# A change to a kernel

A Trainium2 kernel in raw Bass. Each change is traced through the code before it is run; then its result is given, and at the end why.

## The inputs

From the reference program:

~~~python
kernel_name = 'mk_flamingo_gated_d2_seqx_r8_72f58e'
~~~

The reference program's inputs, by name, type and shape:

~~~text
x: float32 [8, 128, 512]
ctx_4096: float32 [8, 128, 512]
mask_SxS2_bk0: bool [128, 128]
g_xattn: float32 [2]
g_ffn: float32 [2]
L0_ffn_lora_A: float32 [8, 16, 512]
L0_ffn_lora_B: float32 [8, 512, 16]
L0_ffn_W: float32 [512, 512]
L0_ffn_bias: float32 [512]
L0_ffn_lora_weights: float32 [8]
L1_xattn_w_q: float32 [512, 512]
L1_xattn_w_k: float32 [128, 512]
L1_xattn_w_v: float32 [128, 512]
L1_xattn_w_out: float32 [512, 512]
L1_ffn_A: float32 [64, 16, 512]
L1_ffn_B: float32 [64, 512, 16]
L1_ffn_Wr: float32 [64, 512]
~~~

## The kernel

This version passes the check below. Parts that the changes do not touch are left out, as marked.

~~~python
from contextlib import ExitStack
import numpy as np
import concourse.bass as bass
from concourse import mybir
F32 = mybir.dt.float32
BF16 = mybir.dt.bfloat16
F32R = mybir.dt.float32r
ALU = mybir.AluOpType
ACT = mybir.ActivationFunctionType
AX = mybir.AxisListType.X
B, S, D = 8, 128, 512
P = 128
C = D // P
PAIRS = B // 2
EPS = 1e-5
DELAYS = 9
TAKEN = -2.0 ** 127
HALF = S // 2
STAND_IN = -1.5 * 2.0 ** 127
FILL = 7
SETS = 3
PICKS = 3 * C + 1
HEADS, GROUPS, DH = 32, 8, 16
HPG = HEADS // GROUPS
PAIRS_G = GROUPS // 2
VW = DH + 1
SLOTS = (0, 1, 0), (0, 0, 1)
TOP_ROW = 3 * 32
STACK = TOP_ROW + 4
EXPERTS, TOPK, RANK = 64, 16, 16
KR = EXPERTS * RANK
KC = KR // P
def transform_matrices():
# ... lines 34 to 39 left out
    sin[HALF] = 0.0
    fa = np.where(re[:, None], cos, -sin)
    w = np.where((k == 0) | (k == HALF), 1.0, 2.0)[:, None] / S
    g1 = np.where(re[:, None], w * cos, -w * sin)
    g2 = np.where(re[:, None], w * sin, w * cos)
    h1 = 0.5 * np.where(re[:, None], w * cos, w * sin)
    h2 = 0.5 * np.where(re[:, None], -w * sin, w * cos)
    h2[0, :] = 0.5
    hr = r < HALF
# ... lines 49 to 52 left out
    less_last[:, S - 1] -= 1.0
    fo = np.where(hr[:, None], oc, -os)
    j1 = (1.0 / S) * np.where(hr[:, None], oc, os)
    j2 = (1.0 / S) * np.where(hr[:, None], -os, oc)
    return {"FA": fa.T, "FL": (fo @ less_last).T, "FO": fo.T,
            "G1": g1, "G2": g2, "H1": h1, "H2": h2, "J1": j1, "J2": j2, "ID": np.eye(S)}
MATS = list(transform_matrices())
def flamingo_kernel(nc, x, ctx_in, mask, mask_t, gates, w_base, lora_a, lora_b, lora_w, bias, wq, wk, wv, wo,
                    moe_a, moe_b, w_router, mats, parity, out):
    with ExitStack() as st:
        def sb(name, shape, dt=F32):
            return st.enter_context(nc.sbuf_tensor(name, shape, dt))
        def sem(name):
            return st.enter_context(nc.semaphore(name))
        def sems(name):
            return [sem(f"{name}{u}") for u in (0, 1)]
        X = sb("X", [P, B, D])
# ... lines 70 to 78 left out
        WQ = sb("WQ", [P, 2, C, D], F32R)
        WK = sb("WK", [P, 2, C, P], F32R)
        WV = sb("WV", [P, 2, C, P], F32R)
        WO = sb("WO", [P, 2, C, D], F32R)
# ... lines 83 to 92 left out
        def sb1(name, shape, dt=F32):
            return early.enter_context(nc.sbuf_tensor(name, shape, dt))
        M = sb1("M", [P, len(MATS), S])
# ... lines 96 to 100 left out
        LA = sb1("LA", [P, D])
        LB = sb1("LB", [P, D])
        lw = sb1("lw", [P, 2])
        BI = sb1("BI", [P, D])
# ... lines 105 to 122 left out
        MA = sb("MA", [P, 2, C, KR], F32R)
        MB = sb("MB", [P, 2, KC, D], F32R)
        WR = sb("WR", [P, 2, C, EXPERTS], F32R)
# ... lines 126 to 130 left out
        kst = sb("kst", [P, 2, PAIRS_G, 2, S], F32R)
        vx = sb("vx", [P, 2, GROUPS, VW])
        xT3 = xT.rearrange("p u w c n -> p (u w c n)").rearrange("p (c w u n) -> p c w u n", c=C, w=2, u=2)
        att, aT = xn, xT
        ET = sb("ET", [P, 4, HPG, S])
# ... lines 136 to 144 left out
        q_turn = nc.dram_tensor("q_turn", (P, 2, 2, HPG * S), F32, kind="Internal").ap()
        k_turn = nc.dram_tensor("k_turn", (P, 2, 2, 2 * S), F32, kind="Internal").ap()
        bank = st.enter_context(nc.psum_tensor("bank", [P, 8, D], F32))
# ... lines 148 to 165 left out
        picked, neg_top, less8 = (sem(n) for n in ("picked", "neg_top", "less8"))
        exp_kept, vals_sub, vals_exp = (sem(n) for n in ("exp_kept", "vals_sub", "vals_exp"))
        exp_c, summed, w_built = (sem(n) for n in ("exp_c", "summed", "w_built"))
        wt_mm, wt_out, we_mm, wo_mm, we_out, inv_mm = (sem(n) for n in ("wt_mm", "wt_out", "we_mm", "wo_mm", "we_out", "inv_mm"))
        even_prod, odd_prod = sem("even_prod"), sem("odd_prod")
        lora_mm, lora_folded, w0_high, w0_low = (sem(n) for n in ("lora_mm", "lora_folded", "w0_high", "w0_low"))
        x_bias = sem("x_bias")
        xT_mm = [sem(f"xT_mm{p}") for p in range(4)]
        xT_high = [sem(f"xT_high{p}") for p in range(4)]
        xT_low = [sem(f"xT_low{p}") for p in range(4)]
        y_mm = sem("y_mm")
        cT_high, cT_low, q_mm, q_high, q_low, k_mm, v_mm, k_set, k_high, k_low, v_set = (
            sem(n) for n in ("cT_high", "cT_low", "q_mm", "q_high", "q_low", "k_mm", "v_mm", "k_set", "k_high", "k_low", "v_set"))
        ones_set = sem("ones_set")
        stacked, maxima_in = sems("stacked"), sems("maxima_in")
        q_away, k_away = sem("q_away"), sem("k_away")
        score_mm, row_max, mT_mm, mT_high, mT_low = (sem(n) for n in ("score_mm", "row_max", "mT_mm", "mT_high", "mT_low"))
        less_mm, probs, av_mm = (sem(n) for n in ("less_mm", "probs", "av_mm"))
        inv_den, att_set, aT_mm, aT_high, aT_low, o_mm = (
            sem(n) for n in ("inv_den", "att_set", "aT_mm", "aT_high", "aT_low", "o_mm"))
        r_mm, h_mm, r_top, r_less, r_top2, r_less2, r_neg, r_exp, r_kept, r_sum, r_inv, gate_set = (
            sem(n) for n in ("r_mm", "h_mm", "r_top", "r_less", "r_top2", "r_less2", "r_neg", "r_exp",
                             "r_kept", "r_sum", "r_inv", "gate_set"))
        hg_set, hT_mm, hT_high, hT_low, e_mm, stored = (
            sem(n) for n in ("hg_set", "hT_mm", "hT_high", "hT_low", "e_mm", "stored"))
        attn_weights = (wq, WQ), (wk, WK), (wv, WV), (wo, WO)
        N_ATTN = len(attn_weights)
        staged = [(w_router, WR, None, 1.0)]
        staged += [(moe_a[:, c:c + 2, :], MA[:, :, c:c + 2, :], None, 1.0) for c in range(0, C, 2)]
        staged += [(moe_b[:, c:c + 4, :], MB[:, :, c:c + 4, :], 3, 2.0) for c in range(0, KC, 4)]
        FIRST = {4: (("c", 0), ("c", 1), ("x", 0), ("x", 1)), 5: (("k", 0), ("q", 0), ("q", 1)), 6: (("v", 1),), 7: ()}
        DELAYED_BANK, EVEN_BANK, ODD_BANK = 0, 1, 2
        CORR_BANK = 4, 3
        TURN_BANK, CYC_BANK, HALF_BANK = 5, 6, 7
        LORA_BANK = CYC_BANK, HALF_BANK, CYC_BANK, HALF_BANK
        LEAD = 3
        RING, INPUT_BANK, LESS_RING, AV_BANK, SPARE = (0, 1), 2, (3, 4), (5, 6), 7
        TURNED_MAX = INPUT_BANK, SPARE
        STEPS = 2 * GROUPS
        MAX_BANKS = 8
        MAX_RING = *RING, *LESS_RING
        def max_bank(u, n):
            if u == 0 or n < MAX_FIRST:
                return bank[:, MAX_RING[n % 4], :]
            return bank[:, RING[n % 2], :]
        MAX_FIRST = 4
        MAX_STEPS = 0, 1
        MAX_TURN = 3
        AHEAD = {1: ("c", 0), 3: ("x", 0), 4: ("c", 1), 5: ("x", 1), 7: ("q", 0), 9: ("q", 1), 11: ("k", 0), 13: ("v", 1)}
        AHEAD_BANK = {("x", 0): INPUT_BANK, ("x", 1): INPUT_BANK, ("c", 0): INPUT_BANK, ("c", 1): INPUT_BANK,
                      ("q", 0): RING[0], ("q", 1): RING[1], ("k", 0): INPUT_BANK, ("v", 1): RING[1]}
        FIRST_BANK = {**AHEAD_BANK, ("c", 1): RING[1], ("x", 0): RING[0], ("x", 1): LESS_RING[0]}
        def input_bank(pair, item, n):
            first = isinstance(pair, int) and pair == 0
            return bank[:, (FIRST_BANK if first else AHEAD_BANK)[item, n], :]
        block = st.enter_context(nc.Block())
        @block.sync
        def _(sp):
            for u in (0, 1):
                for p in range(4):
                    sp.sem_inc(x_new[p][u], 1)
            def rows_in(b):
                sp.dma_start(X[:, b, :], x[b]).then_inc(x_in[b], 16)
            def context_in(b):
                if b >= 2:
                    sp.wait_ge(half_mm, b - 1)
                sp.dma_start(ctx_s[:, b % 2, :], ctx_in[b % B]).then_inc(ctx_ld[b % 2], 16)
            def both_halves(b):
                v = b % SETS
                sp.wait_ge(cyc_out, 2 * b + 2)
                sp.dma_start(B1s[v][HALF + 1:S], B1s[v][1:HALF]).then_inc(cyc_twice[b % 2], 16)
                sp.dma_start(B2s[v][1:HALF], B2s[v][HALF + 1:S]).then_inc(cyc_twice[b % 2], 16)
                sp.dma_start(B2s[v][0:1], ctx_in[b, S - 1:S]).then_inc(cyc_twice[b % 2], 16)
                sp.wait_ge(half_out, 2 * b + 2)
                sp.dma_start(C1s[v][HALF:S], C1s[v][0:HALF]).then_inc(half_twice[b % 2], 16)
                sp.dma_start(C2s[v][0:HALF], C2s[v][HALF:S]).then_inc(half_twice[b % 2], 16)
            sp.dma_start(M[:, 0:2, :], mats[:, 0:2, :]).then_inc(mats_in, 16)
            context_in(0)
            rows_in(0)
            rows_in(1)
            context_in(1)
            sp.dma_start(M[:, 2:, :], mats[:, 2:, :]).then_inc(rest_in, 16)
# ... lines 248 to 266 left out
            def stack(pair, after_group):
                def keys_away():
                    sp.wait_ge(k_low, pair + 1)
                    sp.dma_start(k_turn, kp[:].rearrange("p w u e n -> p w u (e n)").bitcast(F32)).then_inc(k_away, 16)
                if not after_group:
                    keys_away()
                sp.wait_ge(q_low, 2 * pair + 2)
                sp.dma_start(q_turn, qp[:].rearrange("p w u j n -> p w u (j n)").bitcast(F32)).then_inc(q_away, 16)
                if after_group:
# ... lines 276 to 288 left out
            def maxima(i, u):
                sp.wait_ge(mT_low, 2 * i + u + 1)
                for e in (0, 1):
                    for part in (0, 1):
                        row = TOP_ROW + 2 * e + part
                        sp.dma_start(qst[row:row + 1, u, :, :].rearrange("p r (j n) -> p (r j) n", j=HPG).bitcast(F32),
                                     mT[16 * e:16 * e + 16, u, part, :].bitcast(F32)).then_inc(maxima_in[u], 16)
            stack(0, None)
            maxima(0, 0)
            with sp.Fori(0, PAIRS - 1) as i:
# ... lines 299 to 311 left out
        def _(pool):
# ... lines 313 to 318 left out
            def inverse_std(p, b, u):
                pool.wait_ge(stats_done[p], b + 1)
                pool.wait_ge(consts_set, 4)
                g.tensor_tensor(rstd[:, bass.ds(b, 1)], stats[:, b, 1:2], neg_half[:], ALU.pow).then_inc(rstd_done[p], 1)
            def normalise_early(b):
                inverse_std(0, b, b % 2)
                pool.wait_ge(rstd_done[0], b + 1)
                pool.wait_ge(a_mm, b - 1)
                g.tensor_scalar(xn[:, b % 2, :], X[:, b, :], stats[:, b, 0:1], rstd[:, b:b + 1],
                                ALU.subtract, ALU.mult).then_inc(normed[0], 1)
            def correlation_products(b):
                pool.wait_ge(x_spec_out, b - 1)
                pool.wait_ge(cyc_twice[b % 2], 48 * (b // 2) + 48)
                pool.wait_ge(corr_mm, b - 1)
                for n, Bs in enumerate((B1s, B2s)):
                    g.tensor_tensor(corr_terms[:, b % 2, n, :], x_spec[:, b % 2, :], Bs[b % SETS], ALU.mult).then_inc(corr_prod, 1)
            def even_products(b):
                pool.wait_ge(we_out, b + 1)
                if b:
                    pool.wait_ge(inv_mm, b)
                for n, Bs in enumerate((B1s, B2s)):
                    g.tensor_tensor(delay_terms[:, n, :], even_s[:], Bs[b % SETS], ALU.mult).then_inc(even_prod, 1)
            def attention_split(n):
                parts = attn_weights[n][1]
                pool.wait_ge(attn_high, n + 1)
                g.tensor_tensor(parts[:, 1], raw_attn[n], parts[:, 0].bitcast(F32), ALU.subtract).then_inc(raw_split, 1)
            def base_low(c):
                pool.wait_ge(w0_high, c + 1)
                g.tensor_tensor(W0p[:, 1, c, :], W0[:, c, :], W0p[:, 0, c, :].bitcast(F32), ALU.subtract).then_inc(w0_low, 1)
# ... lines 348 to 353 left out
            def split(n):
# ... lines 355 to 358 left out
                pool.dma_start(w, src).then_inc(raw_in, 16)
                scales = sum(x[2] is not None for x in staged[:n])
                pool.wait_ge(raw_in, 16 * (n + 1))
                if gate is not None:
                    g.tensor_scalar(w, w, tg[:, gate:gate + 1], factor, ALU.mult, ALU.mult).then_inc(raw_scaled, 1)
                    pool.wait_ge(raw_scaled, scales + 1)
# ... lines 365 to 410 left out
        def _(act):
# ... lines 412 to 416 left out
            def copy(dst, src):
                return a.activation(dst, src, ACT.Copy)
            def context_spectra(b):
                v = b % SETS
                act.wait_ge(cyc_mm, b + 1)
                if b >= SETS:
                    act.wait_ge(even_prod, 2 * (b - SETS) + 2)
                copy(B1s[v][0:HALF + 1], bank[0:HALF + 1, CYC_BANK, :]).then_inc(cyc_out, 1)
                copy(B2s[v][HALF:S], bank[HALF:S, CYC_BANK, :]).then_inc(cyc_out, 1)
                act.wait_ge(half_mm, b + 1)
                if b >= SETS:
                    act.wait_ge(odd_prod, 2 * (b - SETS) + 2)
                copy(C1s[v][0:HALF], bank[0:HALF, HALF_BANK, :]).then_inc(half_out, 1)
                copy(C2s[v][HALF:S], bank[HALF:S, HALF_BANK, :]).then_inc(half_out, 1)
            def rows_spectrum(b):
                act.wait_ge(a_mm, b + 1)
                if b >= 4:
                    act.wait_ge(corr_prod, 2 * (b - 3))
                copy(x_spec[:, b % 2, :], bank[:, TURN_BANK, :]).then_inc(x_spec_out, 1)
            def exponentials(b):
                u = b % 2
                act.wait_ge(neg_top, b + 1)
                act.wait_ge(less8, C * b + C)
                if b >= 2:
                    act.wait_ge(exp_kept, b - 1)
                for c in range(C):
                    a.activation(expc[:, u, c, :], bank[:, CORR_BANK[u], c * S:(c + 1) * S], ACT.Exp,
                                 bias=ntop[:, u, c:c + 1]).then_inc(exp_c, 1)
            def top_exponentials(b):
                act.wait_ge(vals_sub, b + 1)
                a.activation(vals[:, b % 2, :, :], vals[:, b % 2, :, :], ACT.Exp).then_inc(vals_exp, 1)
            def weights_turned(b):
                act.wait_ge(wt_mm, b + 1)
                if b >= 2:
                    act.wait_ge(wo_mm, b - 1)
                copy(wT[:, b % 2, :], bank[:, TURN_BANK, :]).then_inc(wt_out, 1)
            def even_spectrum(b):
                act.wait_ge(we_mm, b + 1)
                if b:
                    act.wait_ge(even_prod, 2 * b)
                copy(even_s[:], bank[:, EVEN_BANK, :]).then_inc(we_out, 1)
# ... lines 458 to 463 left out
            for b in range(B):
# ... lines 465 to 479 left out
                if b == 6:
# ... lines 481 to 483 left out
                    for n, (_, parts) in enumerate(attn_weights):
                        copy(parts[:, 0], raw_attn[n]).then_inc(attn_high, 1)
            def ahead_high(pair, item, n):
                o = input_bank(pair, item, n)
                if item == "x":
# ... lines 489 to 493 left out
                elif item == "q":
                    act.wait_ge(q_mm, 2 * pair + n + 1)
                    for u in (0, 1):
                        copy(qp[:, 0, u, 2 * n:2 * n + 2, :],
                             o.rearrange("p (j u n) -> p j u n", j=2, u=2)[:, :, u, :]).then_inc(q_high, 1)
                elif item == "k":
                    act.wait_ge(k_set, 2 * pair + 2)
                    copy(kp[:, 0, :, :, :], kf[:]).then_inc(k_high, 1)
            def turned_high(b, u):
                act.wait_ge(xT_mm[1], b + 1)
                copy(xT2[:, u, 0, :, :], bank[:, 6 + u, :]).then_inc(xT_high[1], 1)
# ... lines 505 to 508 left out
            for b in range(B // 2, B):
                if b + 1 < B:
                    turned_high(b + 1, 1 - b % 2)
                for item in FIRST[b]:
                    ahead_high(0, *item)
            def experts_high(b, u):
                act.wait_ge(xT_mm[3], b + 1)
                copy(xT[:, u, 0, :, :], bank[:, 4 * u, :]).then_inc(xT_high[3], 1)
            def router_exp(b, u):
                act.wait_ge(r_neg, b + 1)
                act.wait_ge(r_less, b + 1)
                a.activation(re[:, u, :], bank[:, 4 * u + 1, 0:EXPERTS], ACT.Exp, bias=rs[:, u, 0:1]).then_inc(r_exp, 1)
            def minus_maxima(i, u):
                act.wait_ge(mT_mm, 2 * i + u + 1)
                a.activation(mT[:, u, 0, :], bank[0:HEADS, TURNED_MAX[u], 0:S], ACT.Copy, scale=-1.0).then_inc(mT_high, 1)
            def attention(i, ahead):
                for s in range(STEPS):
                    if s >= 4:
                        act.wait_ge(av_mm, STEPS * i + s - 3)
                    act.wait_ge(less_mm, STEPS * i + s + 1)
                    a.activation(ET[:, s % 4, :, :], bank[:, LESS_RING[s % 2], :], ACT.Exp,
                                 scale=DH ** -0.5).then_inc(probs, 1)
                    if s == MAX_TURN:
                        minus_maxima(i, 1)
                    if ahead and s in AHEAD:
                        ahead_high(i + 1, *AHEAD[s])
                    if s == 12:
                        act.wait_ge(aT_mm, 2 * i + 1)
                        copy(aT[:, 0, 0, :, :], bank[:, SPARE, :]).then_inc(aT_high, 1)
                if not ahead:
                    experts_high(0, 0)
                act.wait_ge(aT_mm, 2 * i + 2)
                copy(aT[:, 1, 0, :, :], bank[:, SPARE, :]).then_inc(aT_high, 1)
                if ahead:
                    minus_maxima(i + 1, 0)
                else:
                    router_exp(0, 0)
                    experts_high(1, 1)
# ... lines 547 to 550 left out
            def turned_gated_high(b, u):
                for q in (0, 1):
                    act.wait_ge(hT_mm, 2 * b + q + 1)
                    copy(hT[u][:, 0, 4 * q:4 * q + 4, :], bank[:, 4 * u + q, :]).then_inc(hT_high, 1)
# ... lines 555 to 564 left out
        def _(dve):
            v = nc.vector
            def settle():
                v.memset(tick[:], 0.0)
            def token_stats(p, b, u):
                settle()
                v.bn_stats(bn[:, u, :], X[:, b, :]).then_inc(bn_done[p], 1)
                dve.wait_ge(bn_done[p], b + 1)
                settle()
                v.bn_aggr(mv[:, u, :], bn[:, u, :]).then_inc(mv_done[p], 1)
                dve.wait_ge(mv_done[p], b + 1)
                v.tensor_tensor(stats[:, b, :], mv[:, u, :], zero_eps[:], ALU.add).then_inc(stats_done[p], 1)
            def low(dst, whole, high):
                return v.tensor_tensor(dst, whole, high.bitcast(F32), ALU.subtract)
            def normalise(p, b, u):
                dve.wait_ge(rstd_done[p], b + 1)
                v.tensor_scalar((xn2 if p == 1 else xn)[:, u, :], X[:, b, :], stats[:, b, 0:1], rstd[:, bass.ds(b, 1)],
                                ALU.subtract, ALU.mult).then_inc(normed[p], 1)
            dve.wait_ge(consts_set, 4)
            def first_stats(b):
                dve.wait_ge(x_in[b], 16)
                v.bn_stats(bn[:, b % 2, :], X[:, b, :]).then_inc(bn_done[0], 1)
                dve.wait_ge(bn_done[0], b + 1)
                v.bn_aggr(mv[:, b % 2, :], bn[:, b % 2, :]).then_inc(mv_done[0], 1)
                dve.wait_ge(mv_done[0], b + 1)
                v.tensor_tensor(stats[:, b, :], mv[:, b % 2, :], zero_eps[:], ALU.add).then_inc(stats_done[0], 1)
            def first_products(b):
                dve.wait_ge(a_mm, b + 1)
                dve.wait_ge(cyc_twice[b], 48)
                for n, Bs in enumerate((B1s, B2s)):
                    v.tensor_tensor(corr_terms[:, b, n, :], bank[:, TURN_BANK, :], Bs[b], ALU.mult).then_inc(first_prod, 1)
            def pick_eight(b):
                u = b % 2
                corr = bank[:, CORR_BANK[u], :].rearrange("p (c s) -> p c s", c=C)
                dve.wait_ge(corr_mm, b + 1)
                settle()
                for c in range(C):
                    v.max(top16[:, u, c, 0:8], corr[:, c, :]).then_inc(picked, 1)
                dve.wait_ge(picked, PICKS * b + C)
                v.tensor_scalar(ntop[:, u, :], top16[:, u, :, 0], -1.0, None, ALU.mult).then_inc(neg_top, 1)
                for c in range(C):
                    v.match_replace(less[:, 0, c, 0:S], top16[:, u, c, 0:8], corr[:, c, :], TAKEN).then_inc(less8, 1)
# ... lines 607 to 634 left out
            def odd_products(b):
                dve.wait_ge(wo_mm, b + 1)
                dve.wait_ge(half_twice[b % 2], 32 * (b // 2) + 32)
                if b:
                    dve.wait_ge(inv_mm, b)
                for n, Cs in enumerate((C1s, C2s)):
                    v.tensor_tensor(delay_terms[:, 2 + n, :], bank[:, ODD_BANK, :], Cs[b % SETS], ALU.mult).then_inc(odd_prod, 1)
            def add_delayed(b):
                u = b % 2
                dve.wait_ge(inv_mm, b + 1)
                v.scalar_tensor_tensor(X[:, b, :], bank[:, DELAYED_BANK, :], tg[:, 0:1], X[:, b, :],
                                       ALU.mult, ALU.add).then_inc(x_new[0][u], 1)
                dve.wait_ge(x_new[0][u], b // 2 + 2)
                token_stats(1, b, u)
            def fold(c):
                dve.wait_ge(scaled, 3)
                dve.wait_ge(lora_mm, c + 1)
                v.tensor_tensor(W0[:, c, :], bank[:, LORA_BANK[c], :], W0[:, c, :], ALU.add).then_inc(lora_folded, 1)
# ... lines 653 to 685 left out
            v.tensor_scalar(never[:], mask_u8[:], 0.0, TAKEN, ALU.is_equal, ALU.mult).then_inc(ready_bf, 1)
            def turned_low(b, u):
                dve.wait_ge(xT_high[1], b + 1)
                low(xT2[:, u, 1, :, :], bank[:, 6 + u, :], xT2[:, u, 0, :, :]).then_inc(xT_low[1], 1)
            def add_feed_forward(b, u, i):
                dve.wait_ge(x_bias, b + 1)
                dve.wait_ge(y_mm, b + 1)
                v.tensor_tensor(X[:, b, :], bank[:, 4 + u, :], x_plus_bias[u], ALU.add).then_inc(x_new[1][u], 1)
                dve.wait_ge(x_new[1][u], i + 2)
                token_stats(2, b, u)
            def ahead_low(pair, item, n):
                o = input_bank(pair, item, n)
                if item == "x":
                    dve.wait_ge(xT_high[2], 2 * pair + n + 1)
                    low(xT3[:, :, 1, n, :], o.rearrange("p (c n) -> p c n", c=C), xT3[:, :, 0, n, :]).then_inc(xT_low[2], 1)
                elif item == "c":
                    dve.wait_ge(cT_high, 2 * pair + n + 1)
                    low(cT[:, :, 1, n, :], o.rearrange("p (c n) -> p c n", c=C), cT[:, :, 0, n, :]).then_inc(cT_low, 1)
                elif item == "q":
                    dve.wait_ge(q_high, 4 * pair + 2 * n + 2)
                    js = slice(2 * n, 2 * n + 2)
                    for u in (0, 1):
                        last = low(qp[:, 1, u, js, :], o.rearrange("p (j u n) -> p j u n", j=2, u=2)[:, :, u, :],
                                   qp[:, 0, u, js, :])
                    last.then_inc(q_low, 1)
                elif item == "k":
                    dve.wait_ge(k_mm, pair + 1)
                    for e in (0, 1):
                        v.tensor_scalar(kf[:, :, e, :], o[:, 0:2 * S].rearrange("p (u n) -> p u n", u=2), par[:, e:e + 1], None,
                                        ALU.mult).then_inc(k_set, 1)
                    values(pair, 0)
                    dve.wait_ge(k_high, pair + 1)
                    low(kp[:, 1, :, :, :], kf[:], kp[:, 0, :, :, :]).then_inc(k_low, 1)
            def values(pair, u):
                dve.wait_ge(v_mm, 2 * pair + u + 1)
                v.tensor_copy(vx[:, u, :, 0:DH], bank[:, AHEAD_BANK["kv"[u], u], (2 + u) * S:(3 + u) * S]
                              .rearrange("p (g w) -> p g w", w=DH)).then_inc(v_set, 1)
            turned_low(0, 0)
            for u in (0, 1):
                v.memset(vx[:, u, :, DH:VW], 1.0).then_inc(ones_set, 1)
                for e in (0, 1):
                    rows = slice(TOP_ROW, STACK)
                    v.tensor_copy(kst[rows, u, :, e, :],
                                  par[rows, 2 + e:3 + e].unsqueeze(2).broadcast_to([4, PAIRS_G, S])).then_inc(ones_set, 1)
            with dve.Fori(0, PAIRS // 2) as i:
                for u in (0, 1):
                    b = 2 * i + u
                    turned_low(b + 1, 1 - u)
                    normalise(1, b + 2, u)
                    add_feed_forward(b, u, i)
            for u in (0, 1):
                normalise(2, u, u)
            for b in range(B // 2, B):
                if b + 1 < B:
                    turned_low(b + 1, 1 - b % 2)
                if b + 2 < B:
                    normalise(1, b + 2, b % 2)
                add_feed_forward(b, b % 2, b // 2)
                for item in FIRST[b]:
                    ahead_low(0, *item)
            values(0, 1)
            def experts_low(b, u):
                dve.wait_ge(xT_high[3], b + 1)
                low(xT[:, u, 1, :, :], bank[:, 4 * u, :], xT[:, u, 0, :, :]).then_inc(xT_low[3], 1)
            def choose_experts(b, u):
                s = bank[:, 4 * u + 1, 0:EXPERTS]
# ... lines 752 to 754 left out
                dve.wait_ge(r_top, b + 1)
                v.tensor_scalar(rs[:, u, 0:1], rt[:, u, 0, 0:1], -1.0, None, ALU.mult).then_inc(r_neg, 1)
                v.match_replace(rl[:, u, 0, :], rt[:, u, 0, :], s, TAKEN).then_inc(r_less, 1)
                dve.wait_ge(r_less, b + 1)
# ... lines 759 to 771 left out
                dve.wait_ge(r_inv, b + 1)
                v.tensor_scalar(G[:, u, :], rk[:, u, :], rs[:, u, 2:3], None, ALU.mult).then_inc(gate_set, 1)
                dve.wait_ge(gate_set, b + 1)
            def gated(b, u):
                for q in (0, 1):
                    dve.wait_ge(h_mm, 2 * b + q + 1)
                    v.tensor_tensor(hg[u][:, 32 * q:32 * q + 32, :],
                                    bank[:, 4 * u + 2 + q, :].rearrange("p (k r) -> p k r", r=RANK),
                                    G[:, u, 32 * q:32 * q + 32].unsqueeze(2).broadcast_to([P, 32, RANK]),
                                    ALU.mult).then_inc(hg_set, 1)
            def attended(b, u, half):
                m = bank[:, AV_BANK[half], 0:4 * HPG * VW].rearrange("p (h w) -> p h w", w=VW)
                dve.wait_ge(av_mm, GROUPS * b + 4 * half + 4)
                v.reciprocal(iden[:, half, :], m[:, :, DH]).then_inc(inv_den, 1)
                dve.wait_ge(inv_den, 2 * b + half + 1)
                o = att[:, u, half * 256:(half + 1) * 256].rearrange("p (h w) -> p h w", w=DH)
                v.tensor_tensor(o, m[:, :, 0:DH], iden[:, half, :].unsqueeze(2).broadcast_to([P, 4 * HPG, DH]),
                                ALU.mult).then_inc(att_set, 1)
            def attention_low(i, u):
                dve.wait_ge(aT_high, 2 * i + u + 1)
                low(aT[:, u, 1, :, :], bank[:, SPARE, :], aT[:, u, 0, :, :]).then_inc(aT_low, 1)
            def add_attention(i, u):
                b = 2 * i + u
                dve.wait_ge(o_mm, b + 1)
                v.tensor_tensor(X[:, b, :], bank[:, SPARE, :], X[:, b, :], ALU.add).then_inc(x_new[2][u], 1)
            def row_maxima(b, u, banks):
                for n in banks:
                    half, r = n // 4, n % 4
                    dve.wait_ge(score_mm, MAX_BANKS * b + n + 1)
                    v.reduce_max(mx[:, u, :, r, 2 * half:2 * half + 2].rearrange("p e j -> p j e"),
                                 max_bank(u, n).rearrange("p (j e s) -> p j e s", j=2, e=2), AX).then_inc(row_max, 1)
            def maxima_low(b, u):
                dve.wait_ge(mT_high, b + 1)
                v.scalar_tensor_tensor(mT[:, u, 1, :], bank[0:HEADS, TURNED_MAX[u], 0:S], -1.0, mT[:, u, 0, :].bitcast(F32),
                                       ALU.mult, ALU.subtract).then_inc(mT_low, 1)
            def attention(i, ahead):
# ... lines 808 to 811 left out
                for s in range(STEPS):
                    if s in MAX_STEPS:
                        row_maxima(2 * i + 1, 1, range(MAX_FIRST + 2 * s, MAX_FIRST + 2 * s + 2))
                    if s == MAX_TURN:
                        maxima_low(2 * i + 1, 1)
                    if ahead and s in AHEAD:
                        ahead_low(i + 1, *AHEAD[s])
                    if not ahead and s == 2:
                        for u in (0, 1):
                            token_stats(3, u, u)
# ... lines 822 to 825 left out
                    if s == 15:
                        add_attention(i, 0)
                        if not ahead:
                            normalise(3, 0, 0)
                attended(2 * i + 1, 1, 1)
                if not ahead:
                    experts_low(0, 0)
                if ahead:
                    values(i + 1, 1)
                    row_maxima(2 * i + 2, 0, (0, 1))
                attention_low(i, 1)
                if ahead:
                    row_maxima(2 * i + 2, 0, range(2, MAX_BANKS))
                else:
                    normalise(3, 1, 1)
                    choose_experts(0, 0)
                if ahead:
                    maxima_low(2 * i + 2, 0)
                add_attention(i, 1)
                if not ahead:
                    gated(0, 0)
                    experts_low(1, 1)
# ... lines 848 to 852 left out
            def turned_gated_low(b, u):
                for q in (0, 1):
                    dve.wait_ge(hT_high, 2 * b + q + 1)
                    low(hT[u][:, 1, 4 * q:4 * q + 4, :], bank[:, 4 * u + q, :], hT[u][:, 0, 4 * q:4 * q + 4, :]).then_inc(hT_low, 1)
            def add_experts(b, u):
                dve.wait_ge(e_mm, b + 1)
                v.tensor_tensor(X[:, b, :], bank[:, 4 * u + 2, :], X[:, b, :], ALU.add).then_inc(x_new[3][u], 1)
            def experts_step(b, u, last_steps=False):
                if not last_steps:
                    token_stats(3, b + 2, u)
                turned_gated_low(b, u)
                if not last_steps:
                    normalise(3, b + 2, u)
                choose_experts(b + 1, 1 - u)
                gated(b + 1, 1 - u)
                if not last_steps:
                    experts_low(b + 2, u)
                add_experts(b, u)
# ... lines 871 to 878 left out
        def _(pe):
            t = nc.tensor
            def mm(o, l, r, start=True, stop=True):
                return t.matmul(o, l, r, start=start, stop=stop)
            def mm3(o, l, r, start=True, stop=True):
                mm(o, l[0], r[0], start, False)
                mm(o, l[0], r[1], False, False)
                return mm(o, l[1], r[0], False, stop)
            def transposes(o, src):
                for c in range(C):
                    last = t.transpose(o[:, c * P:(c + 1) * P], src[:, c * P:(c + 1) * P], ident)
                return last
            pe.wait_ge(mats_in, 16)
            def context_spectra(b):
                c_in = ctx_s[:, b % 2, :]
                pe.wait_ge(ctx_ld[b % 2], 16 * (b // 2) + 16)
                if b:
                    pe.wait_ge(cyc_out, 2 * b)
                mm(bank[:, CYC_BANK, :], mat["FA"], c_in).then_inc(cyc_mm, 1)
                if b:
                    pe.wait_ge(half_out, 2 * b)
                mm(bank[:, HALF_BANK, :], mat["FL"], c_in).then_inc(half_mm, 1)
            def rows_spectrum(b):
                pe.wait_ge(normed[0], b + 1)
                if b in (1, 2):
                    pe.wait_ge(first_prod, 2 * b)
                if b >= LEAD:
                    pe.wait_ge(wt_out, b - 2)
                mm(bank[:, TURN_BANK, :], mat["FA"], xn[:, b % 2, :]).then_inc(a_mm, 1)
            def correlate(b):
                u = b % 2
                if b < 2:
                    pe.wait_ge(first_prod, 2 * b + 2)
                else:
                    pe.wait_ge(corr_prod, 2 * b - 2)
                    pe.wait_ge(exp_c, C * (b - 1))
                for c in range(C):
                    cs = slice(c * P, (c + 1) * P)
                    mm(bank[:, CORR_BANK[u], cs], corr_terms[:, u, 0, cs], mat["G1"], stop=False)
                    last = mm(bank[:, CORR_BANK[u], cs], corr_terms[:, u, 1, cs], mat["G2"], start=False)
                last.then_inc(corr_mm, 1)
            def weights_turned(b):
                pe.wait_ge(w_built, b + 1)
                if b + 2 < B:
                    pe.wait_ge(x_spec_out, b + 1)
                for c in range(C):
                    last = t.transpose(bank[:, TURN_BANK, c * P:(c + 1) * P], wts[:, b % 2, c, :], ident)
                last.then_inc(wt_mm, 1)
            def weight_spectra(b):
                pe.wait_ge(wt_out, b + 1)
                if b:
                    pe.wait_ge(we_out, b)
                mm(bank[:, EVEN_BANK, :], mat["FA"], wT[:, b % 2, :]).then_inc(we_mm, 1)
                if b:
                    pe.wait_ge(odd_prod, 2 * b)
                mm(bank[:, ODD_BANK, :], mat["FO"], wT[:, b % 2, :]).then_inc(wo_mm, 1)
            def delayed_sum(b):
                if b:
                    pe.wait_ge(x_new[0][(b - 1) % 2], (b - 1) // 2 + 2)
                pe.wait_ge(odd_prod, 2 * b + 2)
                mm(bank[:, DELAYED_BANK, :], mat["J1"], delay_terms[:, 2, :], True, False)
                mm(bank[:, DELAYED_BANK, :], mat["J2"], delay_terms[:, 3, :], False, False)
                for n, name in enumerate(("H1", "H2")):
                    pe.wait_ge(even_prod, 2 * b + n + 1)
                    last = mm(bank[:, DELAYED_BANK, :], mat[name], delay_terms[:, n, :], False, n == 1)
                last.then_inc(inv_mm, 1)
            def low_rank(c):
                if c >= 2:
                    pe.wait_ge(lora_folded, c - 1)
                mm(bank[:, LORA_BANK[c], :], LA[:, c * P:(c + 1) * P], LB[:]).then_inc(lora_mm, 1)
# ... lines 949 to 967 left out
                    pe.wait_ge(half_out, 2 * B)
                    low_rank(0)
                    low_rank(1)
                if b == 6:
                    low_rank(2)
                    low_rank(3)
                delayed_sum(b)
            pe.wait_ge(lora_folded, C)
            def turned(b, u):
                pe.wait_ge(normed[1], b + 1)
                transposes(bank[:, 6 + u, :], xn2[:, u, :]).then_inc(xT_mm[1], 1)
            def feed_forward(b, u, i):
                pe.wait_ge(x_new[1][u], i + 1)
                pe.wait_ge(xT_low[1], b + 1)
                for c in range(C):
                    last = mm3(bank[:, 4 + u, :], [xT2[:, u, w, c, :] for w in (0, 1)],
                               [W0p[:, w, c, :] for w in (0, 1)], c == 0, c == C - 1)
                last.then_inc(y_mm, 1)
            turned(0, 0)
            pe.wait_ge(x_new[0][1], PAIRS + 1)
            pe.wait_ge(w0_low, C)
            def ahead_mm(pair, item, n, after_maxima=None):
                o = input_bank(pair, item, n)
                if item == "x":
                    pe.wait_ge(normed[2], 2 * pair + n + 1)
                    if after_maxima is not None:
                        pe.wait_ge(cT_low, 2 * pair + n + 1)
                    transposes(o, xn[:, n, :]).then_inc(xT_mm[2], 1)
                elif item == "c":
                    pe.wait_ge(ctx_ld[n], 16 * pair + 16 * PAIRS + 16)
                    if after_maxima is not None and n == 1:
                        pe.wait_ge(xT_low[2], 2 * pair + 1)
                    elif after_maxima is not None:
                        pe.wait_ge(mT_low, after_maxima)
                    transposes(o, ctx_s[:, n, :]).then_inc(cT_mm[n], 1)
                elif item == "q":
                    pe.wait_ge(xT_low[2], 2 * pair + 2)
                    if n == 1:
                        pe.wait_ge(cT_low, 2 * pair + 2)
                    for j in (0, 1):
                        js = slice((2 * n + j) * P, (2 * n + j + 1) * P)
                        for c in range(C):
                            last = mm3(o[:, j * 2 * S:(j + 1) * 2 * S], [WQ[:, w, c, js] for w in (0, 1)],
                                       [xT3[:, c, w, :, :] for w in (0, 1)], c == 0, c == C - 1)
                    last.then_inc(q_mm, 1)
                elif item == "k":
                    pe.wait_ge(cT_low, 2 * pair + 2)
                    values_mm(o, 0)
                    for c in range(C):
                        last = mm3(o[:, 0:2 * S], [WK[:, w, c, :] for w in (0, 1)], [cT[:, c, w, :, :] for w in (0, 1)],
                                   c == 0, c == C - 1)
                    last.then_inc(k_mm, 1)
                elif item == "v":
                    pe.wait_ge(q_low, 2 * pair + 2)
                    values_mm(o, 1)
            def values_mm(o, u):
                for c in range(C):
                    last = mm3(o[:, (2 + u) * S:(3 + u) * S], [cT[:, c, w, u, :] for w in (0, 1)],
                               [WV[:, w, c, :] for w in (0, 1)], c == 0, c == C - 1)
                last.then_inc(v_mm, 1)
            with pe.Fori(0, PAIRS // 2) as i:
                for u in (0, 1):
                    turned(2 * i + u + 1, 1 - u)
                    feed_forward(2 * i + u, u, i)
            pe.wait_ge(raw_split, N_ATTN)
            for b in range(B // 2, B):
                if b + 1 < B:
                    turned(b + 1, 1 - b % 2)
                feed_forward(b, b % 2, b // 2)
                for item in FIRST[b]:
                    ahead_mm(0, *item)
            pe.wait_ge(ready_bf, 2)
            pe.wait_ge(ones_set, 6)
            attn_rows = slice(0, STACK)
            def scores_for_max(i, u, banks):
                b = 2 * i + u
                for n in banks:
                    half, r = n // 4, n % 4
                    o = max_bank(u, n)
                    if n == 0:
                        pe.wait_ge(stacked[u], 16 * 6 * i + 16 * 6)
                    if n == 1 and u == 0:
                        pe.wait_ge(v_set, b + 2)
                    if n >= 4:
                        pe.wait_ge(row_max, MAX_BANKS * b + n - (3 if u == 0 or n < 6 else 1))
                    elif u == 1:
                        pe.wait_ge(row_max, MAX_BANKS * b)
                    mm(o, ident_bf[:], never[:, 0, :].unsqueeze(1).broadcast_to([P, 4, S]), stop=False)
# ... lines 1056 to 1060 left out
            def turned_maxima(i, u):
                b = 2 * i + u
                if u == 1:
                    pe.wait_ge(x_new[2][1], i + 1)
                pe.wait_ge(row_max, MAX_BANKS * b + MAX_BANKS)
                t.transpose(bank[0:HEADS, TURNED_MAX[u], 0:S],
                            mx[:, u, :, :, :].rearrange("p e r j -> p (e r j)"), ident).then_inc(mT_mm, 1)
            def scores_less_max(i, s):
                u, g = s // GROUPS, s % GROUPS
                o = bank[:, LESS_RING[s % 2], :]
                if g == 0:
                    pe.wait_ge(maxima_in[u], 64 * i + 64)
                if s >= 2:
                    pe.wait_ge(probs, STEPS * i + s - 1)
                else:
                    pe.wait_ge(row_max, MAX_BANKS * (2 * i + 1) + 3 + s)
                mm(o, ident_bf[:], never[:, 1, :].unsqueeze(1).broadcast_to([P, HPG, S]), stop=False)
                mm(o, kst[attn_rows, u, g // 2, g % 2, :], qst[attn_rows, u, g // 2, :], False, True).then_inc(less_mm, 1)
            def attend(i, s):
                u, g = s // GROUPS, s % GROUPS
                if u == 1 and g % 4 == 0:
                    pe.wait_ge(att_set, 4 * i + 1 + g // 4)
                pe.wait_ge(probs, STEPS * i + s + 1)
                for j in range(HPG):
                    at = (g % 4 * HPG + j) * VW
                    last = mm(bank[:, AV_BANK[g // 4], at:at + VW], ET[:, s % 4, j, :], vx[:, u, g, :])
                last.then_inc(av_mm, 1)
            def turned_attention(i, u):
                pe.wait_ge(att_set, 4 * i + 2 * u + 2)
                if u == 0:
                    pe.wait_ge(mT_low, 2 * i + 2)
                else:
                    pe.wait_ge(x_new[2][0], i + 2)
                transposes(bank[:, SPARE, :], att[:, u, :]).then_inc(aT_mm, 1)
            def output_projection(i, u, chunks=range(C)):
                pe.wait_ge(aT_low, 2 * i + u + 1)
                for c in chunks:
                    last = mm3(bank[:, SPARE, :], [aT[:, u, w, c, :] for w in (0, 1)], [WO[:, w, c, :] for w in (0, 1)],
                               c == 0, c == C - 1)
                if C - 1 in chunks:
                    last.then_inc(o_mm, 1)
            def turned_input(b, u):
                pe.wait_ge(normed[3], b + 1)
                transposes(bank[:, 4 * u, :], xn[:, u, :]).then_inc(xT_mm[3], 1)
            def router_mm(b, u):
                pe.wait_ge(xT_low[3], b + 1)
                for c in range(C):
                    last = mm3(bank[:, 4 * u + 1, 0:EXPERTS], [xT[:, u, w, c, :] for w in (0, 1)],
                               [WR[:, w, c, :] for w in (0, 1)], c == 0, c == C - 1)
                last.then_inc(r_mm, 1)
            def experts_in(b, u, i):
                pe.wait_ge(x_new[3][u], i + 1)
                for q in (0, 1):
                    for c in range(C):
                        last = mm3(bank[:, 4 * u + 2 + q, :], [xT[:, u, w, c, :] for w in (0, 1)],
                                   [MA[:, w, c, q * D:(q + 1) * D] for w in (0, 1)], c == 0, c == C - 1)
                    last.then_inc(h_mm, 1)
            def attention(i, ahead):
                scores_for_max(i, 1, range(MAX_FIRST))
                for s in range(STEPS):
# ... lines 1121 to 1125 left out
                    if s == MAX_TURN:
                        turned_maxima(i, 1)
                    if ahead and s in AHEAD:
                        ahead_mm(i + 1, *AHEAD[s], after_maxima=2 * i + 1)
                    if s == 11:
                        turned_attention(i, 0)
# ... lines 1132 to 1135 left out
                if ahead:
                    scores_for_max(i + 1, 0, (0, 1, 2))
                else:
                    turned_input(0, 0)
                turned_attention(i, 1)
                if ahead:
                    scores_for_max(i + 1, 0, (3, 4))
                else:
                    pe.wait_ge(raw_split, N_ATTN + len(staged))
                    router_mm(0, 0)
# ... lines 1146 to 1149 left out
                output_projection(i, 1, range(C // 2, C))
                if not ahead:
                    experts_in(0, 0, 0)
                    turned_input(1, 1)
# ... lines 1154 to 1158 left out
            def turned_gated(b, u):
                hf = hg[u].rearrange("p k r -> p (k r)")
                for q in (0, 1):
                    pe.wait_ge(hg_set, 2 * b + q + 1)
                    transposes(bank[:, 4 * u + q, :], hf[:, q * D:(q + 1) * D]).then_inc(hT_mm, 1)
            def experts_out(b, u):
                for c in range(KC):
                    if c % C == 0:
                        pe.wait_ge(hT_low, 2 * b + c // C + 1)
                    last = mm3(bank[:, 4 * u + 2, :], [hT[u][:, w, c, :] for w in (0, 1)], [MB[:, w, c, :] for w in (0, 1)],
                               c == 0, c == KC - 1)
                last.then_inc(e_mm, 1)
            def experts_step(b, u, i, last_steps=False):
                turned_gated(b, u)
                router_mm(b + 1, 1 - u)
                experts_in(b + 1, 1 - u, i + u)
                if not last_steps:
                    pe.wait_ge(hT_low, 2 * b + 2)
                    turned_input(b + 2, u)
                experts_out(b, u)
# ... lines 1179 to 1185 left out
def kernel(x, ctx_4096, mask_SxS2_bk0, g_xattn, g_ffn, L0_ffn_lora_A, L0_ffn_lora_B, L0_ffn_W, L0_ffn_bias,
# ... lines 1187 to 1190 left out
    def rows_by_chunk(w):
        return w.reshape(-1, P, w.shape[-1]).transpose(1, 0, 2)
    asnp = np.asarray
    g_x, g_f = asnp(g_xattn), asnp(g_ffn)
    gates = np.broadcast_to(np.stack([g_x[0], g_f[0], g_x[1], g_f[1]]), (P, 4))
    wq = asnp(L1_xattn_w_q).reshape(GROUPS, HPG, DH, D).transpose(1, 0, 2, 3).reshape(D, D).T
    m = transform_matrices()
    rows, r = np.arange(P) // DH % 2, np.arange(P) - TOP_ROW
    arrays = {
        "x": asnp(x), "ctx": asnp(ctx_4096), "mask": asnp(mask_SxS2_bk0), "mask_t": asnp(mask_SxS2_bk0).T, "gates": gates,
# ... lines 1201 to 1215 left out
    for name, a in arrays.items():
        a = np.ascontiguousarray(a)
        ins[f"in_{name}"] = a
        args.append(nc.dram_tensor(f"in_{name}", a.shape, mybir.dt.from_np(a.dtype), kind="ExternalInput").ap())
    out = nc.dram_tensor("out", (B, S, D), F32, kind="ExternalOutput").ap()
# ... lines 1221 to 1224 left out
~~~

## The check

Each version is built for the chip and then run in the instruction-level simulator with its race detector on. The run must end, and the outputs must be finite and agree with the reference within bounds. A version can fail by a data race, a semaphore race, a deadlock, NaN or inf, wrong values, a read of memory that it has not written, or a refusal by the build. The simulator fills memory that was never written with NaN and refuses most reads of bytes that still belong to an earlier tile.

## Change 1, to the kernel above

~~~diff
--- before.py
+++ after.py
@@ -211,10 +211,10 @@
         MAX_FIRST = 4
         MAX_STEPS = 0, 1
         MAX_TURN = 3
-        AHEAD = {1: ("c", 0), 3: ("x", 0), 4: ("c", 1), 5: ("x", 1), 7: ("q", 0), 9: ("q", 1), 11: ("k", 0), 13: ("v", 1)}
-        AHEAD_BANK = {("x", 0): INPUT_BANK, ("x", 1): INPUT_BANK, ("c", 0): INPUT_BANK, ("c", 1): INPUT_BANK,
-                      ("q", 0): RING[0], ("q", 1): RING[1], ("k", 0): INPUT_BANK, ("v", 1): RING[1]}
-        FIRST_BANK = {**AHEAD_BANK, ("c", 1): RING[1], ("x", 0): RING[0], ("x", 1): LESS_RING[0]}
+        AHEAD = {1: ("c", 0), 2: ("c", 1), 4: ("x", 0), 5: ("k", 0), 6: ("x", 1), 8: ("q", 0), 9: ("q", 1), 13: ("v", 1)}
+        AHEAD_BANK = {("c", 0): INPUT_BANK, ("c", 1): RING[1], ("x", 0): RING[0], ("k", 0): INPUT_BANK, ("x", 1): RING[1],
+                      ("q", 0): RING[0], ("q", 1): RING[1], ("v", 1): RING[1]}
+        FIRST_BANK = {**AHEAD_BANK, ("x", 1): LESS_RING[0]}
         def input_bank(pair, item, n):
             first = isinstance(pair, int) and pair == 0
             return bank[:, (FIRST_BANK if first else AHEAD_BANK)[item, n], :]
~~~

### Trace

1. One hunk, constants only.
   - `AHEAD` changes from c0@1, x0@3, c1@4, x1@5, q0@7, q1@9, k0@11, v1@13 to c0@1, c1@2, x0@4, k0@5, x1@6, q0@8, q1@9, v1@13.
   - `AHEAD_BANK` now puts c1 in bank 1 (was 2), x0 in bank 0 (was 2) and x1 in bank 1 (was 2). c0 and k0 stay in 2, q0 in 0, q1 and v1 in 1.
   - `FIRST_BANK` resolves to c0=2, c1=1, x0=0, x1=3, q0=0, q1=1, k=2, v1=1. These are the same values as before.
   - Semaphores met through these tables include `cT_mm`, `cT_high`, `cT_low`, `xT_mm[2]`, `xT_low[2]`, `q_*`, `k_*`, `v_mm`, `v_set`. No wait line is edited.

2. Pair 0. `FIRST` is untouched and calls `ahead_mm(0, *item)` with `after_maxima` None, so both the banks and the waits stay as they were. After it, `cT_low` is 2 and `xT_low[2]` is 2, one increment each for n = 0 and 1 in `ahead_low`.

3. Loop trip i=0, `ahead` true, so pair = 1 and `after_maxima` = 1. At s=1 PE runs c0: `pe.wait_ge(mT_low, after_maxima)`, i.e. mT_low >= 1. `maxima_low(0, 0)` must have counted for this; the sync engine also waits on it in `maxima(0, 0)` before its loop. The target bank is 2, unchanged. c0 proceeds as before, and DVE then takes `cT_low` to 3.

4. At s=2 PE now runs `ahead_mm(1, "c", 1, after_maxima=1)`. Its branch is `if after_maxima is not None and n == 1: pe.wait_ge(xT_low[2], 2 * pair + 1)`, so it needs `xT_low[2]` >= 3. Who supplies the third increment? `ahead_low` for "x" does, on pair 1, n=0. It waits on `xT_high[2]`, whose ScalarE lines are left out. What they copy, the x0 data in bank 0 for pair 1, is written only by the PE transposes ending in `.then_inc(xT_mm[2], 1)`.

5. Where does PE issue those transposes? In `attention`, `if ahead and s in AHEAD: ahead_mm(i + 1, *AHEAD[s], ...)` now places x0 at s=4, two steps after c1. The PE waits in its own instruction stream, so a wait at s=2 holds back everything at s=4. In the old order x0@3 preceded c1@4, and the wait protected shared bank 2.

6. Could another engine still raise `xT_low[2]`? DVE calls `ahead_low(1, "c", 1)` at s=2 and x0 only at s=4. The c1 call waits for `cT_high` >= 4, and the c1 transposes that feed it are unissued. ScalarE walks the same `AHEAD`; part of its `ahead_high` is left out, but it has no c1 result to copy. DVE therefore stops at c1, and even if it did not, PE has produced no x0 for pair 1. No printed line adds another increment of `xT_low[2]`. The cycle is c1 wait → x0 low → x0 transpose → c1 on PE.

7. Numbers for the other trips: i=1 would need 5 with 4 available, and i=2 would need 7 with 6. Each would block likewise, but i=0 is never left.

8. Does something fail before s=2 of i=0? Steps s=0 and s=1 carry the same items and banks as before, and the bank constants are legal indices 0 to 3 of an 8-bank tensor. The transposes write 512 fp32 columns, exactly one 2 KiB bank. Nothing new touches memory before the blocked wait, since c1's write to bank 1 follows it.

9. Remaining places, briefly.
   - c1 in bank 1 would come before `turned_maxima` at s=3, which carries the wait for all eight `row_max`. DVE reads of maxima n=5 and n=7 in bank 1 are not covered by the printed c1 waits, though some PE attention lines are left out.
   - k0 at s=5 runs `values(pair, 0)`, which writes `vx[:, 0, ...]`, while `attend` for u=0 reads `vx[:, u, g, :]` through g=7. `v_mm` alone does not order that overwrite after the later reads.
   - x0 in bank 0 at s=4 follows `turned_maxima`, so its maxima readers are done.
   - x1 waits for `cT_low` >= 4, which clears c1 from bank 1. q0 and q1 wait for `xT_low[2]` >= 4, which clears x0 and x1. k0 waits for `cT_low` >= 4, which clears bank 2.

10. Weighing: the `vx` overwrite and the bank 1 reuse are possible races, but both lie behind the s=2 wait. The blocked wait needs 3 from a semaphore holding 2, and its only producer, DVE's x0 low, needs the x0 transposes, which come later on the same PE stream, so it holds on every schedule. The forecast is a deadlock in the first looped attention pair.

Verdict before the run: it deadlocks (chance of passing: 2 in 100).

### Result

The version deadlocked.

~~~text
DeadlockException: Deadlock detected!
simulate(): machine quiescent with 17 timeline(s) still parked — deadlock:
  Core 0: PE waits for DVE, DVE waits for ACT, ACT waits for PE.
  The program has branches, so an instruction said to be still to come may never run.
  Core 0: PE is stuck at I-2995 (Matmult, kernel.py:889): xT_low2 (Sem200) is 2 and must be >= 3. DVE I-1907 (TensorTensor, kernel.py:578) would add 1, but comes 2 instructions after I-1903, where DVE is stuck; 1 more instruction would add to it.
  Core 0: DV
~~~

## Trying a fix

Step 4 already found the stopping wait. The PE timeline is held at `xT_low2`, value 2 against 3, by the c1 branch. The increment it wants belongs to x0, which the new `AHEAD` line puts at s=4. The message is cut after its first entry. Bank 1 needs `row_max` instead, and step 9's `vx` overwrite needs moving.

~~~diff
--- before.py
+++ after.py
@@ -714,7 +714,10 @@
                         v.tensor_scalar(kf[:, :, e, :], o[:, 0:2 * S].rearrange("p (u n) -> p u n", u=2), par[:, e:e + 1], None,
                                         ALU.mult).then_inc(k_set, 1)
-                    values(pair, 0)
                     dve.wait_ge(k_high, pair + 1)
                     low(kp[:, 1, :, :, :], kf[:], kp[:, 0, :, :, :]).then_inc(k_low, 1)
+                elif item == "v":
+                    if not isinstance(pair, int):
+                        dve.wait_ge(av_mm, STEPS * pair - GROUPS)
+                    values(pair, 0)
             def values(pair, u):
                 dve.wait_ge(v_mm, 2 * pair + u + 1)
@@ -997,5 +1000,5 @@
                     pe.wait_ge(ctx_ld[n], 16 * pair + 16 * PAIRS + 16)
                     if after_maxima is not None and n == 1:
-                        pe.wait_ge(xT_low[2], 2 * pair + 1)
+                        pe.wait_ge(row_max, MAX_BANKS * after_maxima + MAX_BANKS)
                     elif after_maxima is not None:
                         pe.wait_ge(mT_low, after_maxima)
~~~

All eight `row_max` counts come from DVE steps 0 and 1, so c1 can start and bank 1 is free. At s=13 the `av_mm` wait covers all eight reads of `vx[:, 0]`; bank 2 stays unused until the later maxima. The main risk is `att`, which aliases `xn`: if a left-out line runs `attended` at s=3, it overwrites the input of x0. Likely it runs later, so a pass is favoured. Chance of passing: 80 in 100.

The patched version passed the check.

The pass confirms that c1 can run at s=2 in bank 1, behind `row_max`; the patched version was not run on a chip. It cures the deadlock and keeps the change's tables, but gives up the early `vx` copy. No run tested that hunk alone. The forecast's "All eight `row_max` counts come from DVE steps 0 and 1" is false: printed lines give those steps n=4 to 7. Where `attended` runs was a guess at left-out lines.

## Why change 1 failed

The rule comes from the code: PE takes its stream in order, so it cannot wait for a result whose producer needs a later PE instruction. Before the change, x0 at s=3 preceded c1 at s=4, and the wait protected their shared bank 2.

A chip would hang too: the Trainium skill's page "Debugging Trainium Hangs" names unsatisfiable semaphore waits as a cause (not run).

The trace in hindsight. The forecast was right. Steps 4 to 6 decided it.

Step 6 set aside partly unseen `ahead_high` lines, and the leg of the message in which ACT waits for PE settles that doubt. Step 9's two races were never reached, so the failing run settles neither. Step 9 is wrong, though, that the printed c1 waits leave the reads of n=5 and n=7 uncovered: `xT_low[2]` can reach 3 only after the x0 transposes, which follow `turned_maxima` and its wait for all eight `row_max`. So the bank 1 reuse, which step 10 also lists as a possible race, could become one only once that wait was taken out. The patched version orders both: c1 waits for the full `row_max` count, and `values(pair, 0)` moves to the item at s=13 behind an `av_mm` wait. Its pass shows that this order is sufficient, not that either race would have occurred without it. How far `attend` trails in the loop remains in left-out lines.

To carry over. When a schedule table is reordered, list each wait inside the moved items and check that no link of its producer chain needs an instruction that comes after the wait in the waiting engine's own stream; a wait that guarded a shared bank may have to be replaced by one for the last readers of the new bank. Check too what each moved item overwrites.
